# A change to a kernel

A Trainium2 kernel in Tile for eight cores. Each change is traced through the code before it is run; then its result is given, and at the end why.

## The inputs

From the reference program:

~~~python
kernel_name = 'mk_seq_postln_d1_jaxref_r4_db6922'
~~~

The reference program's inputs, by name, type and shape, before any split over the cores:

~~~text
L0_attn_x: bfloat16 [4, 1024, 256]
L0_attn_W_DQ: bfloat16 [256, 64]
L0_attn_W_UQ: bfloat16 [64, 256]
L0_attn_W_QR: bfloat16 [64, 128]
L0_attn_W_DKV: bfloat16 [256, 64]
L0_attn_W_UK: bfloat16 [64, 256]
L0_attn_W_UV: bfloat16 [64, 256]
L0_attn_W_KR: bfloat16 [256, 8]
L0_attn_W_O: bfloat16 [256, 256]
L0_ffn_Wg: bfloat16 [256, 8]
L0_ffn_W1: bfloat16 [8, 256, 512]
L0_ffn_b1: bfloat16 [8, 512]
L0_ffn_W2: bfloat16 [8, 512, 256]
L0_ffn_b2: bfloat16 [8, 256]
~~~

## The kernel

This version passes the check below. Lines that stand in the diff are not repeated here, as marked.

~~~python
import math
import ml_dtypes
import numpy as np
from concourse import bass, mybir
BF = mybir.dt.bfloat16
# ... lines 6 to 61 stand in the diff
        tc.psum_pool(name="psS", bufs=2) as psS,
# ... lines 63 to 380 stand in the diff
                    ev[:], ob[:].rearrange("p a b -> p (a b)"), remote_sem=rv, repeat="R p f -> S p R f"
# ... lines 382 to 401 stand in the diff
~~~

## The check

Each version is built for the chip and then run in the instruction-level simulator with its race detector on. The run must end, and the outputs must be finite and agree with the reference within bounds. A version can fail by a data race, a semaphore race, a deadlock, NaN or inf, wrong values, a read of memory that it has not written, or a refusal by the build. The simulator fills memory that was never written with NaN and refuses most reads of bytes that still belong to an earlier tile. Tile gives a tile its slot at its first write; tiles of one tag take their slots in the order in which the code first writes them, while other ready work may be reordered; a deadlock over slots is found when the kernel is built.

## Change 1, to the kernel above

~~~diff
--- before.py
+++ after.py
@@ -6,56 +6,45 @@
 F32 = mybir.dt.float32
 ACTF = mybir.ActivationFunctionType
 ALU = mybir.AluOpType
-AX = mybir.AxisListType
 S, D, H, E, F = 1024, 256, 16, 8, 512
 NQ = S // 2
 EPS = 1e-5
 CSC = 1.0 / math.sqrt(24.0)
 def input_shard_spec():
     return {"L0_attn_x": (("core_a", "core_b"), None, None)}
-def _consts():
+def _tables():
     bf = ml_dtypes.bfloat16
-    ident = np.eye(128)
-    place = np.zeros((128, 4, 128))
-    for h in range(H):
-        for d in range(8):
-            place[h * 8 + d, h // 4, 32 * (h % 4) + 16 + d] = 1.0
-    sel = np.zeros((128, 8, 128))
-    for e in range(E):
-        sel[e, e, :] = 1.0
-    krp = np.zeros((128, 128))
-    for j in range(4):
-        for d in range(8):
-            krp[64 + d, 32 * j + 16 + d] = 1.0
-    cst = np.concatenate([ident, place.reshape(128, -1), sel.reshape(128, -1), krp], 1)
-    inv = 10000.0 ** (-np.arange(0, 8, 2) / 8.0)
+    inv = np.repeat(10000.0 ** (-np.arange(0, 8, 2) / 8.0), 2)
     p = np.arange(128)[:, None]
     i = np.arange(64)[None, :]
-    par_dep = []
+    tabs = []
     for par in range(2):
-        tok = 2 * np.arange(NQ) + par
-        ang = tok[None, :] * np.repeat(inv, 2)[:, None]
-        cq = np.tile(np.cos(ang), (16, 1))
-        sq = np.tile(np.sin(ang), (16, 1))
         m = np.where(p < 64, i >= p, (i >= p - 64) if par else (i > p - 64)).astype(float)
-        kb, hf, il = np.meshgrid(np.arange(8), np.arange(2), np.arange(64), indexing="ij")
-        ktok = (2 * (64 * kb + il) + np.where(hf == 0, par, 1 - par)).reshape(-1)
-        kang = ktok[None, :] * np.repeat(inv, 2)[:, None]
-        kc = np.zeros((128, S))
-        ks = np.zeros((128, S))
-        kc[64:72] = np.cos(kang)
-        ks[64:72] = np.sin(kang)
-        par_dep.append(np.concatenate([cq, sq, m, kc, ks], 1))
-    return cst.astype(bf), np.stack(par_dep).astype(bf)
+        cols = [m]
+        for c in range(4):
+            il = np.arange(64)
+            tok = []
+            for r in range(2):
+                kb = 2 * c + r
+                tok += [2 * (64 * kb + il) + par, 2 * (64 * kb + il) + 1 - par]
+            tok = np.concatenate(tok)
+            co, si = np.ones((4, 32, 256)), np.zeros((4, 32, 256))
+            co[:, 16:24] = np.cos(tok[None] * inv[:, None])
+            si[:, 16:24] = np.sin(tok[None] * inv[:, None])
+            cols += [co.reshape(128, 256), si.reshape(128, 256)]
+        tabs.append(np.concatenate(cols, 1))
+    return np.eye(128).astype(bf), np.stack(tabs).astype(bf)
 def kernel(tc, ins, outs):
     nc = tc.nc
     out = outs[0]
-    cst_np, par_np = _consts()
-    cst_d = nc.inline_tensor(cst_np, name="kcst")
-    par_d = nc.inline_tensor(par_np, name="kpar")
+    id_np, tab_np = _tables()
+    id_d = nc.inline_tensor(id_np, name="kident")
+    tab_d = nc.inline_tensor(tab_np, name="ktab")
     pid = nc.sync.partition_id()
     par = pid % 2
     x = ins["L0_attn_x"]
+    ET = mybir.EngineType
+    V_, A_, G_, T_ = nc.vector, nc.scalar, nc.gpsimd, nc.tensor
     with (
         tc.sbuf_pool(name="w", bufs=1) as wp,
         tc.sbuf_pool(name="work", bufs=2) as kp,
@@ -63,318 +52,357 @@
         tc.psum_pool(name="psO", bufs=1) as psO,
         tc.psum_pool(name="psM", bufs=2) as psM,
         tc.psum_pool(name="psY", bufs=1) as psY,
+        tc.manual_schedule(engines={ET.PE, ET.Activation, ET.DVE, ET.Pool, ET.SP}),
     ):
-        xo = wp.tile([128, 4, D], BF, name="xo")
-        xh = wp.tile([128, 4, D], BF, name="xh")
+        def W(shape, name, dt=BF):
+            return wp.tile(shape, dt, name=name)
+        xo, xh = W([128, 4, D], "xo"), W([128, 4, D], "xh")
         xv = x[0, :, :].rearrange("(t p two) d -> two p t d", two=2, p=128)
-        nc.sync.dma_start(out=xo[:], in_=xv[bass.ds(par, 1), :, :, :])
-        nc.sync.dma_start(out=xh[:], in_=xv[bass.ds(1 - par, 1), :, :, :])
-        cst = wp.tile([128, cst_np.shape[1]], BF, name="cst")
-        nc.scalar.dma_start(out=cst[:], in_=cst_d[:, :])
-        ident = cst[:, 0:128]
-        wdq = wp.tile([128, 2, 64], BF, name="wdq")
-        nc.scalar.dma_start(out=wdq[:], in_=ins["L0_attn_W_DQ"][:, :].rearrange("(k p) n -> p k n", p=128))
-        wkv = wp.tile([128, 2, 128], BF, name="wkv")
-        nc.gpsimd.memset(wkv[:], 0.0)
-        wkr = wp.tile([128, 2, 8], BF, name="wkr")
-        wdkv = wp.tile([128, 2, 64], BF, name="wdkv")
-        nc.scalar.dma_start(out=wdkv[:], in_=ins["L0_attn_W_DKV"][:, :].rearrange("(k p) n -> p k n", p=128))
-        nc.scalar.dma_start(out=wkr[:], in_=ins["L0_attn_W_KR"][:, :].rearrange("(k p) n -> p k n", p=128))
-        wuq = wp.tile([64, 256], BF, name="wuq")
-        wqr = wp.tile([64, 128], BF, name="wqr")
-        wuk = wp.tile([64, 256], BF, name="wuk")
-        wuv = wp.tile([64, 256], BF, name="wuv")
-        nc.gpsimd.dma_start(out=wuq[:], in_=ins["L0_attn_W_UQ"][:, :])
-        nc.gpsimd.dma_start(out=wqr[:], in_=ins["L0_attn_W_QR"][:, :])
-        nc.gpsimd.dma_start(out=wuk[:], in_=ins["L0_attn_W_UK"][:, :])
-        nc.gpsimd.dma_start(out=wuv[:], in_=ins["L0_attn_W_UV"][:, :])
-        pt = wp.tile([128, par_np.shape[2]], BF, name="pt")
-        nc.sync.dma_start(out=pt[:], in_=par_d[bass.ds(par, 1), :, :])
-        cosq, sinq = pt[:, 0:512], pt[:, 512:1024]
-        mask = pt[:, 1024:1088]
-        cosk, sink = pt[:, 1088 : 1088 + S], pt[:, 1088 + S : 1088 + 2 * S]
-        wo = wp.tile([128, 2, D], BF, name="wo")
+        tab = W([128, tab_np.shape[2]], "tab")
+        mask = tab[:, 0:64]
+        def ld_x(a, b):
+            nc.sync.dma_start(out=xo[:, a:b], in_=xv[bass.ds(par, 1), :, a:b, :])
+            nc.sync.dma_start(out=xh[:, a:b], in_=xv[bass.ds(1 - par, 1), :, a:b, :])
+        ld_x(0, 1)
+        nc.sync.dma_start(out=tab[:, 0:576], in_=tab_d[bass.ds(par, 1), :, 0:576])
+        identt = W([128, 128], "identt")
+        ident = identt[:]
+        wc = W([128, 2, 128], "wc")
+        wkr = W([128, 2, 8], "wkr")
+        wuv = W([128, 256], "wuv")
+        wq = W([128, H, 32], "wq")
+        wqr = W([128, H, 32], "wqr")
+        wk = W([128, H, 32], "wk")
+        nc.scalar.dma_start(out=identt[:], in_=id_d[:, :])
+        nc.scalar.dma_start(out=wc[:, :, 0:64], in_=ins["L0_attn_W_DQ"][:, :].rearrange("(k p) n -> p k n", p=128))
+        nc.scalar.dma_start(out=wc[:, :, 64:128], in_=ins["L0_attn_W_DKV"][:, :].rearrange("(k p) n -> p k n", p=128))
+        nc.gpsimd.dma_start(out=wkr[:], in_=ins["L0_attn_W_KR"][:, :].rearrange("(k p) n -> p k n", p=128))
+        zt = W([128, 512], "zt")
+        V_.memset(zt[:], 0.0)
+        V_.memset(wq[:], 0.0)
+        V_.memset(wqr[:], 0.0)
+        G_.memset(wk[:], 0.0)
+        nc.gpsimd.dma_start(out=wq[0:64, :, 0:16], in_=ins["L0_attn_W_UQ"][:, :].rearrange("c (h d) -> c h d", d=16))
+        nc.gpsimd.dma_start(out=wq[0:64, :, 16:24], in_=ins["L0_attn_W_QR"][:, :].rearrange("c (h d) -> c h d", d=8))
+        nc.gpsimd.dma_start(out=wk[64:128, :, 0:16], in_=ins["L0_attn_W_UK"][:, :].rearrange("c (h d) -> c h d", d=16))
+        nc.scalar.dma_start(out=wuv[64:128, :], in_=ins["L0_attn_W_UV"][:, :])
+        QT = W([128, 4, 4, 4, 128], "QT")
+        V_.memset(QT[:, 0], 0.0)
+        wkp, wkpr = W([128, 2, 4, 32], "wkp"), W([128, 2, 4, 32], "wkpr")
+        V_.memset(wkp[:], 0.0)
+        V_.memset(wkpr[:], 0.0)
+        G_.memset(wuv[0:64, :], 0.0)
+        V = W([128, 8, H, 17], "V")
+        G_.memset(V[:, :, :, 16:17], 1.0)
+        Pd = [W([128, H, 128], "Pd%d" % i) for i in range(2)]
+        for i in range(2):
+            G_.memset(Pd[i][:, :, 0:64], 0.0)
+        wo = W([128, 2, D], "wo")
+        wg = W([128, 2, E], "wg")
+        b1r = W([32, 128], "b1r")
+        b2s = W([128, D], "b2s")
+        w1 = W([128, E, 2, F], "w1")
+        w2 = W([128, E, 4, D], "w2")
+        ld_x(1, 2)
+        nc.sync.dma_start(out=tab[:, 576:], in_=tab_d[bass.ds(par, 1), :, 576:])
+        ld_x(2, 4)
         nc.sync.dma_start(out=wo[:], in_=ins["L0_attn_W_O"][:, :].rearrange("(k p) n -> p k n", p=128))
-        wg = wp.tile([128, 2, E], BF, name="wg")
         nc.sync.dma_start(out=wg[:], in_=ins["L0_ffn_Wg"][:, :].rearrange("(k p) n -> p k n", p=128))
-        b1r = wp.tile([32, 128], BF, name="b1r")
         nc.sync.dma_start(out=b1r[:], in_=ins["L0_ffn_b1"][:, :].rearrange("e (t p) -> (e t) p", p=128))
-        b2s = wp.tile([8, D], BF, name="b2s")
-        nc.sync.dma_start(out=b2s[:], in_=ins["L0_ffn_b2"][:, :])
-        w1 = wp.tile([128, E, 2, F], BF, name="w1")
-        w2 = wp.tile([128, E, 4, D], BF, name="w2")
+        G_.memset(b2s[:], 0.0)
+        nc.sync.dma_start(out=b2s[0:8, :], in_=ins["L0_ffn_b2"][:, :])
         for e in range(0, E, 2):
             nc.sync.dma_start(out=w1[:, e : e + 2], in_=ins["L0_ffn_W1"][e : e + 2, :, :].rearrange("e (k p) f -> p e k f", p=128))
             nc.sync.dma_start(out=w2[:, e : e + 2], in_=ins["L0_ffn_W2"][e : e + 2, :, :].rearrange("e (k p) f -> p e k f", p=128))
+        iota8 = W([128, 8], "iota8", F32)
+        for e in range(E):
+            G_.memset(iota8[:, e : e + 1], float(e))
+        nhalf = W([128, 1], "nhalf", F32)
+        G_.memset(nhalf[:], -0.5)
+        pbp = [W([128, 128], "pbp%d" % t) for t in range(4)]
+        for t in range(4):
+            G_.memset(pbp[t][:], 0.0)
+        for t in range(1, 4):
+            G_.memset(QT[:, t], 0.0)
+        wu = psY.tile([128, 512], F32, tag="y", name="wu")
+        for _ in range(8):
+            T_.matmul(wu[:], zt[:, 0:128], zt[:], start=True, stop=True)
+        V_.tensor_scalar_mul(wqr[0:64, :, 16:24:2], wq[0:64, :, 17:24:2], -1.0)
+        V_.tensor_copy(wqr[0:64, :, 17:24:2], wq[0:64, :, 16:24:2])
         for k in range(2):
-            nc.gpsimd.tensor_copy(wkv[:, k, 0:64], wdkv[:, k, :])
-            nc.gpsimd.tensor_copy(wkv[:, k, 64:72], wkr[:, k, :])
-            nc.gpsimd.tensor_scalar_mul(wkv[:, k, 96:104:2], wkr[:, k, 1::2], -1.0)
-            nc.gpsimd.tensor_copy(wkv[:, k, 97:104:2], wkr[:, k, 0::2])
-        wqrr = wp.tile([64, 128], BF, name="wqrr")
-        nc.gpsimd.tensor_scalar_mul(wqrr[:, 0::2], wqr[:, 1::2], -1.0)
-        nc.gpsimd.tensor_copy(wqrr[:, 1::2], wqr[:, 0::2])
-        wqg = wp.tile([64, H, 32], BF, name="wqg")
-        nc.gpsimd.memset(wqg[:], 0.0)
-        nc.gpsimd.tensor_copy(wqg[:, :, 0:16], wuq[:].rearrange("c (h d) -> c h d", d=16))
-        wkg = wp.tile([72, 4, 128], BF, name="wkg")
-        nc.gpsimd.memset(wkg[:], 0.0)
-        wkgv = wkg[0:64].rearrange("c g (j d) -> c (g j) d", d=32)
-        nc.gpsimd.tensor_copy(wkgv[:, :, 0:16], wuk[:].rearrange("c (h d) -> c h d", d=16))
-        for g in range(4):
-            nc.gpsimd.tensor_copy(wkg[64:72, g, :], cst[64:72, 1664:1792])
-        xT = wp.tile([128, 2, 8, 2, 64], BF, name="xT")
-        for hf, src in ((0, xo), (1, xh)):
-            for k in range(2):
-                tp = psM.tile([128, 4, 128], BF, tag="h", name="tp")
-                for t in range(4):
-                    nc.tensor.transpose(tp[:, t, :], src[:, t, k * 128 : (k + 1) * 128], ident)
-                nc.vector.tensor_copy(xT[:, k, :, hf, :], tp[:].rearrange("p t (a i) -> p (t a) i", i=64))
-        cq_ps = psM.tile([64, 512], F32, tag="h", name="cq_ps")
-        for k in range(2):
-            nc.tensor.matmul(cq_ps[:], wdq[:, k, :], xT[:, k, :, 0, :], start=k == 0, stop=k == 1)
-        cq = wp.tile([64, 512], BF, name="cq")
-        nc.scalar.copy(cq[:], cq_ps[:])
-        ckv = wp.tile([72, S], BF, name="ckv")
-        for c in range(2):
-            kv_ps = psS.tile([128, 512], F32, tag="s", name="kv_ps")
-            for k in range(2):
-                nc.tensor.matmul(
-                    kv_ps[:], wkv[:, k, :], xT[:, k, 4 * c : 4 * c + 4].rearrange("p a b i -> p (a b i)"), start=k == 0, stop=k == 1
+            V_.tensor_copy(wkp[:, k, :, 16:24], wkr[:, k].unsqueeze(1).to_broadcast([128, 4, 8]))
+            V_.tensor_scalar_mul(wkpr[:, k, :, 16:24:2], wkr[:, k, 1::2].unsqueeze(1).to_broadcast([128, 4, 4]), -1.0)
+            V_.tensor_copy(wkpr[:, k, :, 17:24:2], wkr[:, k, 0::2].unsqueeze(1).to_broadcast([128, 4, 4]))
+        KT = W([128, 4, S], "KT")
+        def chunk(c):
+            d = {}
+            tb = tab[:, 64 + 512 * c : 64 + 512 * c + 512]
+            cosk, sink = tb[:, 0:256], tb[:, 256:512]
+            cosq = cosk.rearrange("p (r h i) -> p r h i", r=2, h=2)[:, :, 0]
+            sinq = sink.rearrange("p (r h i) -> p r h i", r=2, h=2)[:, :, 0]
+            def a():
+                tp = psM.tile([128, 2, 2, 128], BF, tag="h", name="tp")
+                for hf, src in ((0, xo), (1, xh)):
+                    for k in range(2):
+                        T_.transpose(tp[:, k, hf, :], src[:, c, k * 128 : (k + 1) * 128], ident)
+                xT = kp.tile([128, 2, 2, 2, 64], BF, tag="xT", name="xT")
+                if c == 0:
+                    V_.tensor_copy(xT[:, 0].rearrange("p r h i -> p h r i"), tp[:, 0].rearrange("p h (r i) -> p h r i", i=64))
+                    A_.copy(xT[:, 1].rearrange("p r h i -> p h r i"), tp[:, 1].rearrange("p h (r i) -> p h r i", i=64))
+                else:
+                    for k in range(2):
+                        V_.tensor_copy(xT[:, k].rearrange("p r h i -> p h r i"), tp[:, k].rearrange("p h (r i) -> p h r i", i=64))
+                d["xT"] = xT
+            def b():
+                xf = [d["xT"][:, k].rearrange("p r h i -> p (r h i)") for k in range(2)]
+                cp = psM.tile([128, 256], F32, tag="h", name="cp")
+                for k in range(2):
+                    T_.matmul(cp[:], wc[:, k, :], xf[k], start=k == 0, stop=k == 1)
+                cs = kp.tile([128, 256], BF, tag="cs", name="cs")
+                (A_.copy if c == 0 else V_.tensor_copy)(cs[:], cp[:])
+                rp = psM.tile([128, 2, 256], F32, tag="h", name="rp")
+                for i, w in enumerate((wkp, wkpr)):
+                    for k in range(2):
+                        T_.matmul(rp[:, i, :], w[:, k].rearrange("p a b -> p (a b)"), xf[k], start=k == 0, stop=k == 1)
+                r1 = kp.tile([128, 2, 256], BF, tag="r1", name="r1")
+                V_.tensor_mul(r1[:], rp[:], tb.rearrange("p (a b) -> p a b", a=2))
+                R = kp.tile([128, 256], BF, tag="R", name="R")
+                V_.tensor_add(R[:], r1[:, 0], r1[:, 1])
+                d["cs"], d["R"] = cs, R
+            def q():
+                own = d["cs"][:].rearrange("p (r h i) -> p r h i", r=2, h=2)[:, :, 0, :]
+                qs = []
+                for nm, w, tbl in (("qa", wq, cosq), ("qb", wqr, sinq)):
+                    ps = psM.tile([128, 4, 2, 64], F32, tag="h", name=nm)
+                    for g in range(4):
+                        T_.matmul(ps[:, g], w[:, 4 * g : 4 * g + 4, :].rearrange("c h d -> c (h d)"), own, start=True, stop=True)
+                    sb = kp.tile([128, 4, 2, 64], BF, tag=nm, name=nm + "s")
+                    V_.tensor_mul(sb[:], ps[:], tbl.unsqueeze(1).to_broadcast([128, 4, 2, 64]))
+                    qs.append(sb)
+                d["q"] = qs
+            def q2():
+                for j in range(4):
+                    r = slice(32 * j, 32 * j + 32)
+                    V_.tensor_add(
+                        QT[r, c, :, j, :],
+                        d["q"][0][r].rearrange("p g a b -> p g (a b)"),
+                        d["q"][1][r].rearrange("p g a b -> p g (a b)"),
+                    )
+            def k(gp):
+                def f():
+                    ps = psM.tile([128, 2, 256], F32, tag="h", name="kps")
+                    for i in range(2):
+                        g = 2 * gp + i
+                        T_.matmul(
+                            ps[:, i], wk[:, 4 * g : 4 * g + 4, :].rearrange("c h d -> c (h d)"), d["cs"][:], start=True, stop=True
+                        )
+                    V_.tensor_add(
+                        KT[:, 2 * gp : 2 * gp + 2, 256 * c : 256 * c + 256], ps[:], d["R"][:].unsqueeze(1).to_broadcast([128, 2, 256])
+                    )
+                return f
+            def v():
+                ps = psM.tile([128, 2, 256], F32, tag="h", name="vps")
+                for r in range(2):
+                    T_.matmul(ps[:, r], d["cs"][:, 128 * r : 128 * r + 128], wuv[:], start=True, stop=True)
+                (A_.copy if c == 0 else V_.tensor_copy)(
+                    V[:, 2 * c : 2 * c + 2, :, 0:16], ps[:].rearrange("p r (h d) -> p r h d", d=16)
                 )
-            sl = slice(512 * c, 512 * c + 512)
-            nc.scalar.copy(ckv[0:64, sl], kv_ps[0:64, :])
-            t1 = kp.tile([72, 512], F32, tag="kr1", name="t1")
-            t2 = kp.tile([72, 512], F32, tag="kr2", name="t2")
-            nc.vector.tensor_mul(t1[64:72], kv_ps[64:72, :], cosk[64:72, sl])
-            nc.vector.tensor_mul(t2[64:72], kv_ps[96:104, :], sink[64:72, sl])
-            nc.vector.tensor_add(ckv[64:72, sl], t1[64:72], t2[64:72])
-        qa = psM.tile([128, 512], F32, tag="h", name="qa")
-        qb = psM.tile([128, 512], F32, tag="h", name="qb")
-        nc.tensor.matmul(qa[:], wqr[:], cq[:], start=True, stop=True)
-        nc.tensor.matmul(qb[:], wqrr[:], cq[:], start=True, stop=True)
-        q1 = kp.tile([128, 512], BF, tag="q1", name="q1")
-        q2 = kp.tile([128, 512], BF, tag="q2", name="q2")
-        qr = wp.tile([128, 512], BF, name="qr")
-        nc.vector.tensor_mul(q1[:], qa[:], cosq)
-        nc.vector.tensor_mul(q2[:], qb[:], sinq)
-        nc.vector.tensor_add(qr[:], q1[:], q2[:])
-        QT = wp.tile([128, 4, 512], BF, name="QT")
-        KT = wp.tile([128, 4, S], BF, name="KT")
-        V = wp.tile([128, 8, H, 32], BF, name="V")
-        nc.gpsimd.memset(V[:], 1.0)
-        def proj_v(kb):
-            v_ps = psM.tile([128, 256], F32, tag="h", name="v_ps")
-            nc.tensor.matmul(v_ps[:], ckv[0:64, 128 * kb : 128 * kb + 128], wuv[:], start=True, stop=True)
-            nc.vector.tensor_copy(V[:, kb, :, 0:16], v_ps[:].rearrange("p (h d) -> p h d", d=16))
-        def proj_q(g):
-            q_ps = psM.tile([128, 512], F32, tag="h", name="q_ps")
-            nc.tensor.matmul(q_ps[:], wqg[:, 4 * g : 4 * g + 4, :].rearrange("c h d -> c (h d)"), cq[:], start=True, stop=False)
-            nc.tensor.matmul(q_ps[:], cst[:, 128 + 128 * g : 256 + 128 * g], qr[:], start=False, stop=True)
-            nc.vector.tensor_copy(QT[:, g, :], q_ps[:])
-        def proj_k(g, c):
-            k_ps = psM.tile([128, 512], F32, tag="h", name="k_ps")
-            nc.tensor.matmul(k_ps[:], wkg[:, g, :], ckv[:, 512 * c : 512 * c + 512], start=True, stop=True)
-            nc.vector.tensor_copy(KT[:, g, 512 * c : 512 * c + 512], k_ps[:])
-        for kb in range(4):
-            proj_v(kb)
-        for g in range(4):
-            proj_q(g)
-            proj_k(g, 0)
-        b1t_ps = psM.tile([128, 32], BF, tag="h", name="b1t_ps")
-        nc.tensor.transpose(b1t_ps[:], b1r[:], cst[0:32, 0:32])
-        nb1 = wp.tile([128, 32], F32, name="nb1")
-        nc.vector.tensor_scalar_mul(nb1[:], b1t_ps[:], -1.0)
-        b1t = wp.tile([128, 32], BF, name="b1t")
-        nc.vector.tensor_copy(b1t[:], b1t_ps[:])
-        iota8 = wp.tile([128, 8], F32, name="iota8")
-        for e in range(E):
-            nc.gpsimd.memset(iota8[:, e : e + 1], float(e))
-        nhalf = wp.tile([128, 1], F32, name="nhalf")
-        nc.gpsimd.memset(nhalf[:], -0.5)
-        def attention(q0):
-            nf = q0 // 64
-            segs = [(kb, 0, 256) for kb in range(nf)] + [(nf + r, 64 * r, 256 - 64 * r) for r in range(4)]
-            pairs = [(segs[i], segs[i + 1]) for i in range(0, len(segs), 2)]
-            osb = kp.tile([128, 4, 256], BF, tag="osb", name="osb")
-            for gp in range(2):
-                o_ps = psO.tile([128, 2, 256], F32, tag="o", name="o_ps")
-                for gi in range(2):
-                    g = 2 * gp + gi
-                    for hp in range(2):
-                        for s0, s1 in pairs:
-                            s_ps = psS.tile([128, 2, 512], F32, tag="s", name="s_ps")
-                            P = kp.tile([128, 2, 512], BF, tag="P", bufs=6, name="P")
-                            off = 0
-                            for kb, qo, n in (s0, s1):
-                                for j in range(2):
-                                    r = 32 * (2 * hp + j)
-                                    nc.tensor.matmul(
-                                        s_ps[:, j, off : off + n],
-                                        KT[r : r + 32, g, 128 * kb : 128 * kb + 128],
-                                        QT[r : r + 32, g, q0 + qo : q0 + qo + n],
-                                        start=True,
-                                        stop=True,
-                                    )
-                                off += n
-                            nc.scalar.activation(P[:, :, 0:off], s_ps[:, :, 0:off], ACTF.Exp, scale=CSC)
-                            if s0[0] >= nf:
-                                n0 = s0[2]
-                                for j in range(2):
-                                    seg = P[:, j, 0 : 2 * n0].rearrange("p (a n) -> p a n", n=n0)[:, :, 0:64]
-                                    nc.gpsimd.tensor_mul(seg, seg, mask.unsqueeze(1).to_broadcast([128, 2, 64]))
-                            off = 0
-                            for kb, qo, n in (s0, s1):
-                                for j in range(2):
-                                    h = 4 * g + 2 * hp + j
-                                    r = 32 * (2 * hp + j)
-                                    nc.tensor.matmul(
-                                        o_ps[r : r + 32, gi, qo : qo + n],
-                                        V[:, kb, h, :],
-                                        P[:, j, off : off + n],
-                                        start=kb == 0,
-                                        stop=kb == segs[-1][0],
-                                        skip_group_check=True,
-                                    )
-                                off += n
-                nc.vector.tensor_copy(osb[:, 2 * gp : 2 * gp + 2, :], o_ps[:])
-            return osb
-        def rstd_of(var, nm):
-            ve = kp.tile([128, 1], F32, tag="ve", name="ve")
-            nc.vector.tensor_scalar_add(ve[:], var, EPS)
-            rs = kp.tile([128, 1], F32, tag="rs", name="rs")
-            nc.gpsimd.tensor_tensor(rs[:], ve[:], nhalf[:], ALU.pow)
-            return rs
-        def norm(dst, src):
-            st = kp.tile([128, 6], F32, tag="st", name="st")
-            nc.vector.bn_stats(st[:], src)
-            mv = kp.tile([128, 2], F32, tag="mv", name="mv")
-            nc.vector.bn_aggr(mv[:], st[:])
-            rs = rstd_of(mv[:, 1:2], "r")
-            nc.vector.tensor_scalar(dst, src, mv[:, 0:1], rs[:], ALU.subtract, ALU.mult)
-        x1 = wp.tile([128, 4, D], BF, name="x1")
-        x1T = wp.tile([128, 2, 512], BF, name="x1T")
-        pT = wp.tile([8, 512], BF, name="pT")
-        pbc = wp.tile([128, 8, 512], BF, name="pbc")
-        def post(q0, osb):
-            for tt in range(2):
-                t = q0 // 128 + tt
-                ts = slice(128 * tt, 128 * tt + 128)
-                ot = psM.tile([128, 4, 4, 32], BF, tag="h", name="ot")
-                for g in range(4):
-                    nc.tensor.transpose(ot[:, g].rearrange("p a b -> p (a b)"), osb[:, g, ts], ident)
-                rd = kp.tile([128, 4, 4, 1], F32, tag="rd", name="rd")
-                nc.vector.reciprocal(rd[:], ot[:, :, :, 16:17])
-                at = kp.tile([128, 4, 4, 16], BF, tag="at", name="at")
-                nc.vector.tensor_mul(at[:], ot[:, :, :, 0:16], rd[:].to_broadcast([128, 4, 4, 16]))
-                aT_ps = psM.tile([128, 2, 128], BF, tag="h", name="aT_ps")
-                atf = at[:].rearrange("p a b d -> p (a b d)")
+            return [a, b, q, q2, k(0), k(1), v]
+        b1t = W([128, 32], "b1t", F32)
+        def prep_b1():
+            b1p = psM.tile([128, 32], BF, tag="h", name="b1p")
+            T_.transpose(b1p[:], b1r[:], identt[0:32, 0:32])
+            V_.tensor_copy(b1t[:], b1p[:])
+        ost = {}
+        def attention(t):
+            steps = []
+            n_all = 16 * (2 * t + 2)
+            cnt = [0]
+            def pv(P, blocks):
+                def f():
+                    if cnt[0] == 0:
+                        ost[t] = psO.tile([128, H, 17], F32, tag="o", name="o_ps")
+                    o = ost[t]
+                    for kb, h, ap in blocks():
+                        T_.matmul(
+                            o[:, h, :], ap, V[:, kb, h, :], start=cnt[0] == 0, stop=cnt[0] == n_all - 1, skip_group_check=True
+                        )
+                        cnt[0] += 1
+                return f
+            def diag2():
+                kb = 2 * t + 1
+                P = Pd[t % 2]
+                def qk():
+                    s = psS.tile([128, 2, 2, 4, 64], F32, tag="s", name="s_ps")
+                    for g in range(4):
+                        T_.matmul(s[:, g // 2, g % 2], KT[:, g, 128 * kb : 128 * kb + 128], QT[:, t, g, :, 64:128], start=True, stop=True)
+                    A_.activation(P[:, :, 64:128], s[:].rearrange("p a b c d -> p (a b c) d"), ACTF.Exp, scale=CSC)
+                    for hh, eng in ((0, V_ if t == 0 else G_), (1, V_)):
+                        seg = P[:, 8 * hh : 8 * hh + 8, 64:128]
+                        eng.tensor_mul(seg, seg, mask.unsqueeze(1).to_broadcast([128, 8, 64]))
+                return qk, pv(P, lambda: [(kb, h, P[:, h, :]) for h in range(H)])
+            def full(kb, gp):
+                P = kp.tile([128, 2, 4, 128], BF, tag="P", bufs=8, name="P")
+                def qk():
+                    s = psS.tile([128, 2, 4, 128], F32, tag="s", name="s_ps")
+                    for i in range(2):
+                        T_.matmul(s[:, i], KT[:, 2 * gp + i, 128 * kb : 128 * kb + 128], QT[:, t, 2 * gp + i], start=True, stop=True)
+                    A_.activation(P[:], s[:], ACTF.Exp, scale=CSC)
+                    if kb == 2 * t:
+                        seg = P[:].rearrange("p a b c -> p (a b) c")[:, :, 0:64]
+                        eng = V_ if t == 0 else G_
+                        eng.tensor_mul(seg, seg, mask.unsqueeze(1).to_broadcast([128, 8, 64]))
+                return qk, pv(P, lambda: [(kb, 8 * gp + i, P[:, i // 4, i % 4, :]) for i in range(8)])
+            def mk(fn, *a):
+                box = {}
+                def qk():
+                    box["s"] = fn(*a)
+                    box["s"][0]()
+                return qk, lambda: box["s"][1]()
+            if t == 0:
+                steps = [mk(full, 0, 0), mk(full, 0, 1), mk(diag2)]
+            else:
+                steps = [mk(diag2), mk(full, 2 * t, 0), mk(full, 2 * t, 1)]
+            steps += [mk(full, kb, gp) for kb in range(2 * t) for gp in range(2)]
+            return steps
+        def norm2(dsts, srcs):
+            mvs = []
+            for src in srcs:
+                st = kp.tile([128, 6], F32, tag="st", name="st")
+                V_.bn_stats(st[:], src)
+                mv = kp.tile([128, 2], F32, tag="mv", name="mv")
+                V_.bn_aggr(mv[:], st[:])
+                ve = kp.tile([128, 1], F32, tag="ve", name="ve")
+                V_.tensor_scalar_add(ve[:], mv[:, 1:2], EPS)
+                rs = kp.tile([128, 1], F32, tag="rs", name="rs")
+                G_.tensor_tensor(rs[:], ve[:], nhalf[:], ALU.pow)
+                mvs.append((mv, rs))
+            for dst, src, (mv, rs) in zip(dsts, srcs, mvs):
+                V_.tensor_scalar(dst, src, mv[:, 0:1], rs[:], ALU.subtract, ALU.mult)
+        x1 = W([128, 4, D], "x1")
+        x1T = W([128, 2, 512], "x1T")
+        pb = W([128, 4, 8], "pb", F32)
+        acc = W([128, 4, D], "acc", F32)
+        def post(t):
+            d = {}
+            def s1():
+                o = ost[t]
+                rd = kp.tile([128, H, 1], F32, tag="rd", name="rd")
+                V_.reciprocal(rd[:], o[:, :, 16:17])
+                at = kp.tile([128, H, 16], BF, tag="at", name="at")
+                V_.tensor_mul(at[:], o[:, :, 0:16], rd[:].to_broadcast([128, H, 16]))
+                d["at"] = at
+            def s2():
+                ap = psM.tile([128, 2, 128], BF, tag="h", name="aT_ps")
+                atf = d["at"][:].rearrange("p h d -> p (h d)")
                 for k in range(2):
-                    nc.tensor.transpose(aT_ps[:, k, :], atf[:, 128 * k : 128 * k + 128], ident)
+                    T_.transpose(ap[:, k, :], atf[:, 128 * k : 128 * k + 128], ident)
                 aT = kp.tile([128, 2, 128], BF, tag="aT", name="aT")
-                nc.vector.tensor_copy(aT[:], aT_ps[:])
+                V_.tensor_copy(aT[:], ap[:])
+                d["aT"] = aT
+            def s3():
                 w_ps = psM.tile([128, 256], F32, tag="h", name="w_ps")
                 for k in range(2):
-                    nc.tensor.matmul(w_ps[:], aT[:, k, :], wo[:, k, :], start=k == 0, stop=k == 1)
+                    T_.matmul(w_ps[:], d["aT"][:, k, :], wo[:, k, :], start=k == 0, stop=k == 1)
                 xp = kp.tile([128, 256], F32, tag="xp", name="xp")
-                nc.vector.tensor_add(xp[:], w_ps[:], xo[:, t, :])
-                norm(x1[:, t, :], xp[:])
-                xt_ps = psM.tile([128, 2, 128], BF, tag="h", name="xt_ps")
+                V_.tensor_add(xp[:], w_ps[:], xo[:, t, :])
+                norm2([x1[:, t, :]], [xp[:]])
+            def s4():
+                xt = psM.tile([128, 2, 128], BF, tag="h", name="xt_ps")
                 for k in range(2):
-                    nc.tensor.transpose(xt_ps[:, k, :], x1[:, t, 128 * k : 128 * k + 128], ident)
-                gs = slice(128 * t, 128 * t + 128)
-                nc.vector.tensor_copy(x1T[:, :, gs], xt_ps[:])
+                    T_.transpose(xt[:, k, :], x1[:, t, 128 * k : 128 * k + 128], ident)
+                V_.tensor_copy(x1T[:, :, 128 * t : 128 * t + 128], xt[:])
+            def s5():
                 l_ps = psM.tile([128, 8], F32, tag="h", name="l_ps")
                 for k in range(2):
-                    nc.tensor.matmul(l_ps[:], x1T[:, k, gs], wg[:, k, :], start=k == 0, stop=k == 1)
-                lg = kp.tile([128, 8], F32, tag="lg", name="lg")
-                nc.vector.tensor_copy(lg[:], l_ps[:])
-                mx = kp.tile([128, 8], F32, tag="mx", name="mx")
-                nc.vector.max(mx[:], lg[:])
-                ix = kp.tile([128, 8], mybir.dt.uint32, tag="ix", name="ix")
-                nc.vector.max_index(ix[:], mx[:], lg[:])
-                ixf = kp.tile([128, 8], F32, tag="ixf", name="ixf")
-                nc.vector.tensor_copy(ixf[:], ix[:])
-                nm = kp.tile([128, 1], F32, tag="nm", name="nm")
-                nc.vector.tensor_scalar_mul(nm[:], mx[:, 0:1], -1.0)
-                ex = kp.tile([128, 8], F32, tag="ex", name="ex")
-                sm = kp.tile([128, 1], F32, tag="sm", name="sm")
-                nc.scalar.activation(ex[:], lg[:], ACTF.Exp, bias=nm[:], accum_out=sm[:])
-                rsm = kp.tile([128, 1], F32, tag="rsm", name="rsm")
-                nc.vector.reciprocal(rsm[:], sm[:])
-                exn = kp.tile([128, 8], F32, tag="exn", name="exn")
-                nc.vector.tensor_scalar_mul(exn[:], ex[:], rsm[:])
-                m1 = kp.tile([128, 8], F32, tag="m1", name="m1")
-                nc.vector.scalar_tensor_tensor(m1[:], iota8[:], ixf[:, 0:1], exn[:], ALU.is_equal, ALU.mult)
-                m2 = kp.tile([128, 8], F32, tag="m2", name="m2")
-                nc.vector.scalar_tensor_tensor(m2[:], iota8[:], ixf[:, 1:2], exn[:], ALU.is_equal, ALU.mult)
-                pb = kp.tile([128, 8], BF, tag="pb", name="pb")
-                nc.vector.tensor_add(pb[:], m1[:], m2[:])
-                pt_ps = psM.tile([8, 128], BF, tag="h", name="pt_ps")
-                nc.tensor.transpose(pt_ps[:], pb[:], ident)
-                nc.vector.tensor_copy(pT[:, gs], pt_ps[:])
-            for e in range(0, E, 2):
-                b_ps = psM.tile([128, 2, 256], F32, tag="h", name="b_ps")
-                for k in range(2):
-                    nc.tensor.matmul(
-                        b_ps[:, k, :], cst[0:8, 640 + 128 * (e + k) : 768 + 128 * (e + k)], pT[:, q0 : q0 + 256], start=True, stop=True
-                    )
-                nc.vector.tensor_copy(pbc[:, e : e + 2, q0 : q0 + 256], b_ps[:])
-        def make_c():
-            crow = wp.tile([128, 2, 256], BF, name="crow")
-            for a in range(2):
-                c_ps = psM.tile([128, 256], F32, tag="h", name="c_ps")
-                for j in range(4):
-                    e = 4 * a + j
-                    for k in range(4):
-                        nc.tensor.matmul(
-                            c_ps[32 * j : 32 * j + 1, :], b1t[:, 4 * e + k : 4 * e + k + 1], w2[:, e, k, :], start=k == 0, stop=k == 3
-                        )
-                for j in range(4):
-                    nc.vector.tensor_copy(crow[32 * j : 32 * j + 1, a, :], c_ps[32 * j : 32 * j + 1, :])
-            c8 = wp.tile([8, 256], BF, name="c8")
-            for a in range(2):
-                for j in range(4):
-                    nc.sync.dma_start(out=c8[4 * a + j : 4 * a + j + 1, :], in_=crow[32 * j : 32 * j + 1, a, :])
-            return c8
-        def moe(q0, c8):
-            y_ps = psY.tile([128, 2, 256], F32, tag="y", name="y_ps")
-            first = True
-            for tt in range(2):
-                ps = slice(q0 + 128 * tt, q0 + 128 * tt + 128)
-                nc.tensor.matmul(y_ps[:, tt, :], pT[:, ps], b2s[:], start=first, stop=False, skip_group_check=True)
-                first = False
-                nc.tensor.matmul(y_ps[:, tt, :], pT[:, ps], c8[:], start=False, stop=False, skip_group_check=True)
+                    T_.matmul(l_ps[:], x1T[:, k, 128 * t : 128 * t + 128], wg[:, k, :], start=k == 0, stop=k == 1)
+                def sm(shape, nm, dt=F32):
+                    return kp.tile(shape, dt, tag=nm, name=nm)
+                lg, mx, ix, ixf = sm([128, 8], "lg"), sm([128, 8], "mx"), sm([128, 8], "ix", mybir.dt.uint32), sm([128, 8], "ixf")
+                V_.tensor_copy(lg[:], l_ps[:])
+                V_.max(mx[:], lg[:])
+                nm = sm([128, 1], "nm")
+                V_.tensor_scalar_mul(nm[:], mx[:, 0:1], -1.0)
+                ex, su, rs = sm([128, 8], "ex"), sm([128, 1], "su"), sm([128, 1], "rsu")
+                A_.activation(ex[:], lg[:], ACTF.Exp, bias=nm[:], accum_out=su[:])
+                V_.max_index(ix[:], mx[:], lg[:])
+                V_.tensor_copy(ixf[:], ix[:])
+                m1 = sm([128, 8], "m1")
+                V_.tensor_scalar(m1[:], iota8[:], ixf[:, 0:1], None, ALU.is_equal)
+                V_.scalar_tensor_tensor(m1[:], iota8[:], ixf[:, 1:2], m1[:], ALU.is_equal, ALU.add)
+                V_.reciprocal(rs[:], su[:])
+                V_.scalar_tensor_tensor(pb[:, t, :], ex[:], rs[:], m1[:], ALU.mult, ALU.mult)
+                V_.tensor_copy(pbp[t][:, 0:8], pb[:, t, :])
+            def s6():
+                pt = psM.tile([128, 128], BF, tag="h", name="pt_ps")
+                T_.transpose(pt[:], pbp[t][:], ident)
+                pT = kp.tile([128, 128], BF, tag="pT", name="pT")
+                V_.tensor_copy(pT[:], pt[:])
+                d["pT"] = pT
+            def s7():
+                b_ps = psM.tile([128, 256], F32, tag="h", name="b_ps")
+                T_.matmul(b_ps[:], d["pT"][:], b2s[:], start=True, stop=True)
+                V_.tensor_add(acc[:, t, :], b_ps[:], x1[:, t, :])
+            return [s1, s2, s3, s4, s5, s6, s7]
+        def moe(tiles, pattern):
+            q0, n = 128 * tiles[0], 128 * len(tiles)
+            nt = len(tiles)
+            fpb = 512 // n
+            d = {}
+            def w1s(e, f0):
+                def fn():
+                    if f0 == 0:
+                        d["hs", e] = kp.tile([128, 4, n], BF, tag="hs%d" % n, bufs=3, name="hs")
+                    h_ps = psM.tile([128, fpb, n], F32, tag="h", name="h_ps")
+                    for i in range(fpb):
+                        for k in range(2):
+                            T_.matmul(
+                                h_ps[:, i],
+                                w1[:, e, k, 128 * (f0 + i) : 128 * (f0 + i) + 128],
+                                x1T[:, k, q0 : q0 + n],
+                                start=k == 0,
+                                stop=k == 1,
+                            )
+                    for i in range(fpb):
+                        f = f0 + i
+                        bias = b1t[:, 4 * e + f : 4 * e + f + 1]
+                        if pattern[f]:
+                            A_.activation(d["hs", e][:, f], h_ps[:, i], ACTF.Relu, bias=bias)
+                        else:
+                            V_.tensor_scalar(d["hs", e][:, f], h_ps[:, i], bias, 0.0, ALU.add, ALU.max)
+                return fn
+            def w2s(e, i):
+                def fn():
+                    if nt == 2:
+                        if i == 0:
+                            d["y", e] = psY.tile([128, 2, 256], F32, tag="y", name="y_ps")
+                        y = d["y", e][:, i, :]
+                    else:
+                        if e % 2 == 0:
+                            d["y", e] = d["y", e + 1] = psY.tile([128, 2, 256], F32, tag="y", name="y_ps")
+                        y = d["y", e][:, e % 2, :]
+                    t = tiles[i]
+                    for f in range(4):
+                        T_.matmul(y, d["hs", e][:, f, 128 * i : 128 * i + 128], w2[:, e, f, :], start=f == 0, stop=f == 3)
+                    V_.scalar_tensor_tensor(acc[:, t, :], y, pb[:, t, e : e + 1], acc[:, t, :], ALU.mult, ALU.add)
+                return fn
+            def fin():
+                ob = wp.tile([128, nt, 256], BF, name="ob%d" % q0)
+                norm2([ob[:, i, :] for i in range(nt)], [acc[:, t, :] for t in tiles])
+                return ob
+            f1 = lambda e: [w1s(e, f0) for f0 in range(0, 4, fpb)]
+            f2 = lambda e: [w2s(e, i) for i in range(nt)]
+            seq = f1(0)
             for e in range(E):
-                hs = kp.tile([128, 4, 256], BF, tag="hs", bufs=3, name="hs")
-                for f in range(4):
-                    h_ps = psM.tile([128, 256], F32, tag="h", name="h_ps")
-                    for k in range(2):
-                        nc.tensor.matmul(
-                            h_ps[:], w1[:, e, k, 128 * f : 128 * f + 128], x1T[:, k, q0 : q0 + 256], start=k == 0, stop=k == 1
-                        )
-                    nc.vector.scalar_tensor_tensor(
-                        hs[:, f, :], h_ps[:], nb1[:, 4 * e + f : 4 * e + f + 1], pbc[:, e, q0 : q0 + 256], ALU.max, ALU.mult
-                    )
-                for tt in range(2):
-                    for f in range(4):
-                        nc.tensor.matmul(
-                            y_ps[:, tt, :],
-                            hs[:, f, 128 * tt : 128 * tt + 128],
-                            w2[:, e, f, :],
-                            start=False,
-                            stop=(e == E - 1 and f == 3),
-                            skip_group_check=True,
-                        )
-            ob = kp.tile([128, 2, 256], BF, tag="ob", name="ob")
-            for tt in range(2):
-                t = q0 // 128 + tt
-                z = kp.tile([128, 256], F32, tag="z", name="z")
-                nc.vector.tensor_add(z[:], y_ps[:, tt, :], x1[:, t, :])
-                norm(ob[:, tt, :], z[:])
-            return ob
-        def send(hf, ob):
-            ev = wp.tile([128, 8, 512], BF, name="ev%d" % hf)
+                a = f1(e + 1) if e + 1 < E else []
+                b = f2(e)
+                for i in range(max(len(a), len(b))):
+                    seq += a[i : i + 1] + b[i : i + 1]
+            return seq, fin
+        def send(tiles, ob):
+            nt = len(tiles)
+            n = nt * 256
+            ev = wp.tile([128, 8, n], BF, name="ev%d" % tiles[0])
             with tc.collective(replica_groups=[list(range(8))], shared_outs=[ev[:]], sems=1) as cc:
                 (rv,) = cc.sems
                 inc = cc.remote_dma_broadcast_einops(
@@ -382,20 +410,64 @@
                 )
                 cc.wait_inc(rv, inc, acquire=[ev[:]])
             for b in range(4):
-                o = out[b, :, :].rearrange("(hf t p two) d -> hf p two t d", hf=2, t=2, p=128, two=2)
+                o = out[b, :, :].rearrange("(t p two) d -> p two t d", t=4, p=128, two=2)
                 eng = nc.sync if b % 2 == 0 else nc.scalar
                 for two in range(2):
-                    eng.dma_start(out=o[hf, :, two, :, :], in_=ev[:, 2 * b + two, :].rearrange("p (t d) -> p t d", d=256))
-        oA = attention(0)
-        post(0, oA)
-        for kb in range(4, 8):
-            proj_v(kb)
-        for g in range(4):
-            proj_k(g, 1)
-        oB = attention(256)
-        c8 = make_c()
-        obA = moe(0, c8)
-        send(0, obA)
-        post(256, oB)
-        obB = moe(256, c8)
-        send(1, obB)
+                    eng.dma_start(
+                        out=o[:, two, tiles[0] : tiles[0] + nt, :], in_=ev[:, 2 * b + two, :].rearrange("p (t d) -> p t d", d=256)
+                    )
+        LAG = 3
+        c0 = chunk(0)
+        for f in c0:
+            f()
+        steps = []
+        for t in range(4):
+            steps += attention(t)
+        fill = {}
+        def put(start, gap, fs):
+            for i, f in enumerate(fs):
+                fill.setdefault(int(start + gap * i), []).append(f)
+        put(0, 0.4, chunk(1))
+        put(3, 0.8, chunk(2))
+        put(9, 1, chunk(3))
+        put(8, 1, [prep_b1])
+        put(3 + LAG, 1.0, post(0))
+        put(10 + LAG, 1.0, post(1))
+        mA, fA = moe([0, 1], (1, 1, 1, 1))
+        put(19, 0.34, mA)
+        put(21 + LAG, 1.0, post(2))
+        m2, f2 = moe([2], (1, 1, 1, 0))
+        tail = []
+        put(31, 0.6, m2)
+        last = len(steps) + LAG
+        for i in range(len(steps) + LAG):
+            if i < len(steps):
+                steps[i][0]()
+            for f in fill.get(i, []):
+                f()
+            if i >= LAG:
+                steps[i - LAG][1]()
+        rest = [f for i in sorted(fill) if i >= last for f in fill[i]]
+        p3 = post(3)
+        k = 2
+        for f in p3[:4]:
+            f()
+            for _ in range(k):
+                if rest:
+                    rest.pop(0)()
+        for f in rest:
+            f()
+        m3, f3 = moe([3], (1, 0, 1, 0))
+        order = [m3[0], p3[4], m3[1], p3[5], p3[6]]
+        for f in order:
+            f()
+        obA = fA()
+        ob2 = f2()
+        send([0, 1], obA)
+        for f in m3[2:8]:
+            f()
+        send([2], ob2)
+        for f in m3[8:]:
+            f()
+        ob3 = f3()
+        send([3], ob3)
~~~

### Trace

1. Hunks in order.
 - The constants shrink to an identity and `tab`, 64+4·512 = 2112 columns.
 - `tc.manual_schedule` over five engines is added. Weights are laid out zero-padded (`wc`, `wq`, `wqr`, `wk`, `wkp`, `wkpr`, `wuv`, `b2s`, `pbp`), and a warm-up tile `wu` uses tag "y".
 - Projections become `chunk(c)` (psM tag "h"), with `QT` block-diagonal [128,4,4,4,128].
 - Attention becomes per-tile steps (tags "s", "P", "o", plus `Pd`).
 - `post` and `moe` are cut into pieces, with `acc` in fp32.
 - There are three sends instead of two, and the driver loop uses `fill` and LAG = 3.

2. Tables. In chunk c, `xT` has columns (r, h, i), h = 0 being own parity. `tok` adds `2*(64*kb+il)+par`, then `+1-par`, for kb = 2c+r: the same order. Cos is 1 and sin 0 except at rows 16:24 of each 32. `tab[:, 0:576]` covers the mask and chunk 0; `576:` covers chunks 1 to 3 and is loaded before `chunk(1)` is written in the code. No column stays unwritten.

3. Zero padding: does any contraction over 128 partitions meet NaN? `cs` rows 0:64 are the query latent and 64:128 the key latent, all written from `cp`. `wq` is memset whole, then rows 0:64 get UQ and QR. `wqr` is memset and filled from `wq[0:64, :, 17:24:2]`, four columns against four in `16:24:2`. `wk` is memset, then rows 64:128 loaded. `wuv` gets rows 64:128 by DMA and 0:64 by `G_.memset(wuv[0:64, :], 0.0)`. `b2s` and `pbp` are zeroed before their partial writes. `wkp` and `wkpr` likewise. Every byte read is written.

4. Query and key arithmetic. `qa` times cos plus `qb` times sin gives plain content in rows 0:16, rotation in 16:24, zeros in 24:32. `q2` adds block j of 32 rows into `QT[r, c, :, j, :]`; the other blocks keep the memset zeros, so contraction over 128 rows of `KT` yields four separate heads. `KT` is content plus `R`, and `R` is nonzero only at rows 16:24. For rotation signs, the even column takes minus the odd one and the odd takes the even, as `wqrr` did. Values hold.

5. PSUM space: `s_ps` is 1024 fp32, two banks, bufs 2: four. `o_ps` is 272 fp32, one bank. psM gives two, psY one. Eight of eight, so it fits. `rp`, `kps`, `vps`, `qa` and two-block `h_ps` are each 512 fp32, exactly one bank, and each matmul output stays inside a bank.

6. Does one start flag suffice for 16 heads in `o_ps`? `start=cnt[0] == 0` fires for the first head only. The Trainium skill's PSUM page says a first matmul clears the written bits of the whole bank on the quadrants it writes, and later ones overwrite where the bit is clear. All outputs have 128 partitions and heads use disjoint columns 17h to 17h+16. Second key blocks then accumulate. For t = 0, `n_all` = 32: two `full` steps of 8 and `diag2` 16. For t = 3, 128 = 7·16+16. The stop falls on the last matmul. In `rp` and `h_ps` each group is finished before the next start clears bits, so nothing is lost there either.

7. Mask. Key block 2t: queries 0:64 masked, 64:128 whole. Block 2t+1: only `64:128` computed and masked; `0:64` of `Pd` was memset to 0 and is never overwritten. The other parity with par 0 uses `i > p-64`, par 1 `>=`. Blocks below 2t are unmasked. Causality matches. `Pd[t % 2]` is rewritten at t = 2 while t = 0 reads precede it, a tracked write-after-read.

8. Driver by hand. Steps per tile are 3, 7, 11, 15; starts 0, 3, 10, 21; total 36; the loop runs i = 0 to 38. Does the single `o` slot cycle? Last `pv` of tile 0 runs at i = 5. `post(0)` begins at 3+3 = 6, and `fill` runs before the `pv` of step 3 in the same trip, so `s1` reads `ost[0]` before `ost[1]` is first written. Tile 1: last `pv` i = 12, `s1` at 13, next `o_ps` at 13 after it. Tile 2: 23, 24, 24. Tile 3 ends at 38, and `p3` follows the loop. The slot always comes free through earlier code.

9. Data before use. `chunk(1)` lands at i = 0,0,0,1,1,2,2; first needed at step 3. `chunk(2)` at 3 to 7, needed at 10. `chunk(3)` at 9 to 15, needed at 21. `prep_b1` at 8, `mA` from 19. At i = 19 `post(1)`'s `s7` was put before `mA`, so `acc` exists before any `w2s`. `mA` has 32 pieces, ending at int(29.54) = 29; `post(2)` ends at 30; `m2` starts at 31. Its pieces 14 and 15 fall at 39 and 40 and go to `rest`. `last` = 39 agrees, so none is dropped or doubled. In the tail `m3[0]` needs `x1T` tile 3 from `p3[3]`, already issued; `m3[2]` is the first `w2s` and follows `p3[6]`.

10. Fixed engine order: can slots deadlock? Every "h" tile is consumed inside the function that writes it, before a third is opened. "s" is consumed in its `qk`. "P" lives three further trips against 8 bufs. `hs` holds two against 3. "y" pairs in `moe([2])` are shared by e and e+1 and end before `m3`. In `fA`, two `mv` and two `rs` against bufs 2. Each wait therefore points to an earlier line, and program order is a valid order for all engines. DMAs on gpsimd that wait for `V_.memset(wq[:], 0.0)` also wait for an earlier line.

11. Shared banks: for c = 0, `V_` and `A_` read halves of `tp` in one bank, and pattern 0 makes `V_` and `A_` read one `h_ps`. The skill says such accesses collide. The Tile dependency tracking serialises two engines on one bank of a tensor, and nothing is in a critical section. No conflict remains.

12. Operand legality. GpSimd touches only SBUF: `P`, `Pd`, `ve`, memsets. Each VectorE instruction has at most one PSUM tensor (`ps` with `tbl`, `b_ps` with `x1`, `y` with `acc`). The broadcast multiply has three free dimensions, as the 3-D layout allows. `q2` inputs and output start in the same quadrant r. `V_.tensor_scalar(m1[:], iota8[:], ixf[:, 0:1], None, ALU.is_equal)` leaves the second operation out; the Trainium skill does not say, and no printed line shows the signature. A small residue of risk.

13. Mixture: `m1` is the top-two indicator, `pb` = ex·(1/sum)·m1, the earlier weights. `acc` starts as b2 mix plus x1, then adds pb·y, with y from relu(h+b1). The old `max(h, -b1)` with the `c8` correction equals this. `b1t` in fp32 is the bias.

14. Sends: `ev0` is 8 KiB, `ev2` and `ev3` 4 KiB each, under distinct names. Output index t of four with `tiles[0] : tiles[0] + nt` covers 0:2, 2, 3. Scalar-queue output DMAs wait for remote data, yet all cores issue the sends in one order and each such wait points to a send issued earlier, so no ring forms. How `tc.collective` behaves under `manual_schedule` is not printed.

15. Weighing: no printed line yields a fault. The riskiest new access is the first write of `ost[t]` into the single psO slot; it is closed by `put(3 + LAG, 1.0, post(0))` and its siblings, with fills ahead of `steps[i - LAG][1]()`. Remaining doubt lies with the builder under manual order, a deadlock or refusal. The forecast is a pass.

Verdict before the run: it passes the check (chance of passing: 77 in 100).

### Result

The version passed the check.

## Why change 1 passed

A near version read memory that it had not written, or went out of bounds:

~~~text
concourse.bass_interp.WorkerFailure: Worker process crashed during simulation: 1 (exit code 1), 2 (exit code 1), 3 (exit code 1), 4 (exit code 1), 5 (exit code 1), 6 (exit code 1), 7 (exit code 1), 8 (exit code 1)
Worker 1 raised RuntimeError: Attempt to read data for sbuf tensor acc_223 (id: 40) accessed memory that's uninitialized
(The other workers' errors are in this exception's `raised`, and on stderr.)
~~~

From that version to this one:

~~~diff
--- before.py
+++ after.py
@@ -432,12 +432,12 @@
         put(9, 1, chunk(3))
         put(8, 1, [prep_b1])
-        put(2 + LAG, 1.0, post(0))
-        put(9 + LAG, 1.0, post(1))
+        put(3 + LAG, 1.0, post(0))
+        put(10 + LAG, 1.0, post(1))
         mA, fA = moe([0, 1], (1, 1, 1, 1))
-        put(16, 0.34, mA)
-        put(20 + LAG, 1.0, post(2))
+        put(19, 0.34, mA)
+        put(21 + LAG, 1.0, post(2))
         m2, f2 = moe([2], (1, 1, 1, 0))
         tail = []
-        put(28, 0.7, m2)
+        put(31, 0.6, m2)
         last = len(steps) + LAG
         for i in range(len(steps) + LAG):
@@ -459,12 +459,11 @@
             f()
         m3, f3 = moe([3], (1, 0, 1, 0))
-        for f in m3[:3]:
-            f()
-        for i, f in enumerate(p3[4:]):
+        order = [m3[0], p3[4], m3[1], p3[5], p3[6]]
+        for f in order:
             f()
         obA = fA()
         ob2 = f2()
         send([0, 1], obA)
-        for f in m3[3:8]:
+        for f in m3[2:8]:
             f()
         send([2], ob2)
~~~

The easiest break is the first `w2s` on a token tile: it reads `acc[:, t, :]`, which only `s7` of `post(t)` writes first. The rule, from Tile's access tracking and the message: a read traced before the write gets no dependency on it, and the simulator refuses most reads of unwritten bytes, this one of `acc` included.

In the near version `post(1)` starts at 9 + LAG = 12, so its `s7` falls in trip 18. `put(16, 0.34, mA)` places the sixth piece, `w2s(0, 1)`, at int(17.7) = 17. It reads tile 1 of `acc` one trip early. In the tail, `m3[:3]` also ran the first `w2s` of tile 3 before `p3[6]`. The message names `acc_223`, not the tile; likely it was tile 1, which comes first.

Now `post(1)` ends in trip 19 and `w2s(0, 1)` falls in int(20.7) = 20. `order = [m3[0], p3[4], m3[1], p3[5], p3[6]]` keeps `m3[2]` behind `p3[6]`.

The same shift moves `s1`. Fills run before `steps[i - LAG][1]()`, so the near version's `s1` in trips 5, 12 and 23 preceded the last PV of tiles 0, 1 and 2 and so would read partial sums; the run stopped at trip 17's read of `acc`, before any output was compared. It now starts in 6, 13 and 24.

The trace in hindsight. The forecast was right. Step 9 decided it: it placed `s7` of tile 1 in trip 19, ahead of the `mA` pieces that read `acc`, and `m3[2]` behind `p3[6]`. Those are the orders the near version broke. Step 8 closed the other half, `s1` against the last PV, and step 15 ranked the first write of `ost[t]` into the psO slot as the riskiest, although the near version keeps that order and its message names `acc`. One detail of step 1 is false, without effect on the forecast: `wc` is not zero-padded, since W_DQ and W_DKV fill all its 128 columns. The pass settles, for the build and simulator, the doubts of step 12 over the omitted second operation and of step 14 over `tc.collective` under `manual_schedule`. It settles nothing about the chip.

To carry over. When pieces of work are interleaved by computed trip numbers, find the trip of each buffer's first write and first read, for an accumulated result also of the last write that the read needs, and the order within a shared trip. Here that means `s7` before the first `w2s` of each tile, and the last PV before `s1`.
